# A change to a kernel

A Trainium2 kernel in raw Bass. Each change is traced through the code before it is run; then its result is given, and at the end why.

## The inputs

From the reference program:

~~~python
kernel_name = 'mk_macaron_d2_jaxref_r8_2c658b'
~~~

The reference program's inputs, by name, type and shape:

~~~text
L0_attn_x: float32 [8, 512, 128]
L0_attn_ln_gamma: float32 [128]
L0_attn_ln_beta: float32 [128]
L0_attn_in_proj_w: float32 [128, 512]
L0_attn_conv_w: float32 [256, 4]
L0_attn_conv_b: float32 [256]
L0_attn_x_proj_w: float32 [256, 40]
L0_attn_dt_proj_w: float32 [8, 256]
L0_attn_dt_proj_b: float32 [256]
L0_attn_A_log: float32 [256, 16]
L0_attn_D: float32 [256]
L0_attn_out_proj_w: float32 [256, 128]
L0_attn_glu_w: float32 [128, 256]
L0_attn_glu_b: float32 [256]
L0_ffn_W_gate: float32 [128, 8]
L0_ffn_W1: float32 [8, 128, 512]
L0_ffn_b1: float32 [8, 512]
L0_ffn_W2: float32 [8, 512, 128]
L0_ffn_b2: float32 [8, 128]
L1_attn_Wqkv: float32 [384, 128]
L1_attn_bqkv: float32 [384]
L1_attn_Wout: float32 [128, 128]
L1_attn_bout: float32 [128]
L1_ffn_w1s: float32 [128, 512]
L1_ffn_w2s: float32 [128, 512]
L1_ffn_w3s: float32 [512, 128]
L1_ffn_W1: float32 [8, 128, 512]
L1_ffn_W2: float32 [8, 128, 512]
L1_ffn_W3: float32 [8, 512, 128]
L1_ffn_Wg: float32 [128, 8]
~~~

## The kernel

This version passes the check below. Parts that the changes do not touch are left out, as marked.

~~~python
from contextlib import ExitStack
import numpy as np
import concourse.bass as bass
from concourse import mybir
F32 = mybir.dt.float32
F32R = mybir.dt.float32r
ALU = mybir.AluOpType
ACT = mybir.ActivationFunctionType
AX = mybir.AxisListType
NSEQ, SEQ, D = 8, 512, 128
P = 128
NT = SEQ // P
EPS = 1e-5
E = 8
HID = 512
HC = HID // P
# ... lines 17 to 26 left out
class Sems:
    def __init__(self, nc, ctx):
        self.nc, self.ctx = nc, ctx
        self.sem = {e: ctx.enter_context(nc.semaphore("done_" + e)) for e in ENGINES}
        self.at = {e: HEADROOM for e in ENGINES}
        self.started = False
    def dma(self, name, start):
        self.sem[name] = self.ctx.enter_context(self.nc.semaphore("dma_" + name))
        self.at[name] = start
class Steps:
    def __init__(self):
        self.steps = []
    def add(self, engine, name, emit, after=()):
        self.steps.append((engine, name, emit, after.split() if isinstance(after, str) else list(after), False))
    def dma(self, name, emit, after="", engine="sp"):
        self.steps.append((engine, name, emit, after.split(), True))
def run(nc, sems, before=None, loop=None, count=0, after=None):
    parts = [(p, n) for p, n in ((before, 1), (loop, count), (after, 1)) if p is not None]
    place, new, at = {}, [], dict(sems.at)
    per_part = []
    for part, n in parts:
        per, base = {}, {}
        looped = part is loop
        for engine, name, _, _, is_dma in part.steps:
            assert name not in place, name
            if is_dma:
                if name not in sems.sem:
                    sems.dma(name, 0 if engine == "pool" else HEADROOM)
                    at[name] = sems.at[name]
# ... lines 56 to 67 left out
    new_engines, sems.started = not sems.started, True
    def emit_all(part, n, per, engine, eng, i):
        waited = {}
        for who, name, emit, after_, is_dma in part.steps:
            if who != engine:
                continue
            for a in after_:
                what, _, lag = a.partition("@")
                s, k, looped, base = place[what]
# ... lines 77 to 85 left out
                eng.wait_ge(sems.sem[s], i * per[s] + value if inside else value)
            emit(eng, i).then_inc(sems.sem[name if is_dma else engine], 16 if is_dma else 1)
    def stream(engine):
        def body(eng):
            if new_engines:
                eng.sem_inc(sems.sem[engine], HEADROOM)
            if engine == "sp":
                for n in new:
                    eng.sem_inc(sems.sem[n], HEADROOM)
# ... lines 95 to 100 left out
            if engine == "sp":
                for part, _ in parts:
                    for s in part.steps:
                        if s[4]:
                            eng.wait_ge(sems.sem[s[1]], at[s[1]])
# ... lines 106 to 112 left out
    sems.at.update(at)
# ... lines 114 to 133 left out
def layernorm(st, n, src, dst, T, after, write_after=""):
# ... lines 135 to 154 left out
    return dict(stats=sb("stats", [P, NT, 6]), mv=sb("mv", [P, NT, 2]), sd=sb("sd", [P, NT]), rs=sb("rs", [P, NT]), tick=sb("tick", [P, 1]))
def transposes(out, src, ident, n=NT):
# ... lines 157 to 161 left out
def split_load(st, name, dram, raw, hi, lo, free=""):
# ... lines 163 to 165 left out
def three(eng, out, ahi, alo, bhi, blo, start, stop, skip=False):
    eng.matmul(out, ahi, bhi, start=start, stop=False, skip_group_check=skip)
    eng.matmul(out, ahi, blo, start=False, stop=False, skip_group_check=skip)
    return eng.matmul(out, alo, bhi, start=False, stop=stop, skip_group_check=skip)
def ffn(nc, sems, C, bank, xin, xout, w, gated):
    NE = E + 1 if gated else E
    NU = 2 if gated else 1
    with ExitStack() as ctx:
        def sb(name, shape, dt=F32):
            return ctx.enter_context(nc.sbuf_tensor(name + w["tag"], shape, dt))
        T = ln_tiles(sb)
        T["eps"] = C["eps"]
        up_hi = [sb(f"up_hi{u}", [P, NE, HID], F32R) for u in range(NU)]
        up_lo = [sb(f"up_lo{u}", [P, NE, HID], F32R) for u in range(NU)]
# ... lines 180 to 197 left out
        NR = 2
        gel = [sb(f"gel{r}", [P, SEQ]) for r in range(NR)] if gated else None
        hf = [sb(f"hf{r}", [P, SEQ]) for r in range(NR)]
        h_hi = [sb(f"h_hi{r}", [P, SEQ], F32R) for r in range(NR)]
        h_lo = [sb(f"h_lo{r}", [P, SEQ], F32R) for r in range(NR)]
        HB = bank[0:4]
        YB = bank[4:6]
        TB, GB = bank[6], bank[7]
        st = Steps()
# ... lines 207 to 271 left out
        pre = Steps()
        prep(pre, 0, 0, 0)
        pre.steps = [(a, b, c, d + ((["wg.lo"] + ([] if gated else ["b1"])) if b == "p0.gate" else []), f) for a, b, c, d, f in pre.steps]
        st.steps += pre.steps
        run(nc, sems, before=st)
        loop = Steps()
        for q in range(2):
# ... lines 279 to 304 left out
            def up(j, q=q):
                e, c = jobs[j]
                def emit(eng, i):
                    for u in range(NU):
                        s = slice(c * P, (c + 1) * P)
                        x = three(eng, HB[(j % nb) * NU + u][:], up_hi[u][:, e, s], up_lo[u][:, e, s], xT_hi[q][:], xT_lo[q][:], True, True)
                    return x
                name = f"h{q}.last" if j == len(jobs) - 1 else f"h{q}.{j}"
                main.add("pe", name, emit, px + " " + rd(j, nb))
                r = j % NR
                hn = name
                if gated:
                    main.add("act", f"g{q}.{j}", lambda eng, i: eng.activation(gel[r][:], HB[(j % nb) * NU][:], ACT.Gelu), hn + " " + nm("f", j, NR))
                    main.add("dve", f"f{q}.{j}", lambda eng, i: eng.tensor_tensor(hf[r][:], gel[r][:], HB[(j % nb) * NU + 1][:], ALU.mult), f"g{q}.{j} " + nm("l", j, NR))
                    main.add("act", f"i{q}.{j}", lambda eng, i: eng.copy(h_hi[r][:], hf[r][:]), f"f{q}.{j} " + nm("y", j, NR))
                else:
                    b = b1[:, e, c:c + 1]
                    main.add("act", f"f{q}.{j}", lambda eng, i: eng.activation(hf[r][:], HB[j % nb][:], ACT.Relu, bias=b), hn + " " + nm("l", j, NR))
                    main.add("act", f"i{q}.{j}", lambda eng, i: eng.activation(h_hi[r][:], HB[j % nb][:], ACT.Relu, bias=b), nm("y", j, NR))
                main.add("dve", f"l{q}.{j}", lambda eng, i: eng.tensor_tensor(h_lo[r][:], hf[r][:], h_hi[r][:].bitcast(F32), ALU.subtract), f"i{q}.{j} f{q}.{j} " + nm("y", j, NR))
            def rd(j, nb):
                return nm("f" if gated else "i", j, nb)
            def down(j, q=q):
                e, c = jobs[j]
                r = j % NR
                Y = YB[e % 2]
                def emit(eng, i):
                    for k in range(NT):
                        t = slice(k * P, (k + 1) * P)
                        x = three(eng, Y[:, t], h_hi[r][:, t], h_lo[r][:, t], dn_hi[:, e, c, :], dn_lo[:, e, c, :],
                                  c == 0 and k == 0, c == HC - 1 and k == NT - 1, skip=True)
                    return x
                free = ""
                if c == 0:
                    ee = e - 2
                    if ee >= 0:
                        free = f"a{q}.{ee}"
                    else:
                        ee = NE + ee
                        if NE % 2:
                            ee = NE - 1 if e % 2 == 0 else NE - 2
                        free = (f"acc{1 - q}.last" if ee == NE - 1 else f"a{1 - q}.{ee}") + ("@1" if q == 0 else "")
                main.add("pe", f"y{q}.{j}", emit, f"l{q}.{j} i{q}.{j} " + free)
                if c == HC - 1:
                    def accum(eng, i):
                        for k in range(NT):
                            x = eng.scalar_tensor_tensor(acc[q][:, k, :], Y[:, k * P:(k + 1) * P], mk[q][:, k, e:e + 1], acc[q][:, k, :], ALU.mult, ALU.add)
                        return x
                    prev = (f"acc{q}.x" + ("" if gated else f" b{q}.acc")) if e == 0 else f"a{q}.{e - 1}"
                    main.add("dve", f"acc{q}.last" if e == NE - 1 else f"a{q}.{e}", accum, f"y{q}.{j} {pn} " + prev)
            LEAD = 2
# ... lines 356 to 367 left out
        run(nc, sems, loop=loop, count=NSEQ // 2)
def consts(nc, sems, sb):
    C = dict(ident=sb("ident", [P, P]), eps=sb("eps", [P, 1]), one=sb("one", [P, 1]), pow2=sb("pow2", [P, E]))
    st = Steps()
    st.add("pool", "c.id0", lambda eng, i: eng.memset(C["ident"][:], 0.0))
    st.add("pool", "c.id", lambda eng, i: eng.affine_select(out=C["ident"][:], in_=C["ident"][:], compare_op=ALU.not_equal, fill=1.0,
                                                          base=0, pattern=[[-1, P]], channel_multiplier=1), "c.id0")
# ... lines 375 to 381 left out
    run(nc, sems, before=st)
    return C
def ffn0_weights(a):
    return dict(tag="_f0", up=[lambda e: a["L0_ffn_W1"][e]], down=lambda e: a["L0_ffn_W2"][e].rearrange("(c p) d -> p c d", p=P),
                gate=a["L0_ffn_W_gate"], b1=a["L0_ffn_b1"].rearrange("e (c p) -> (e c) p", p=P), b2=a["L0_ffn_b2"])
def ffn1_weights(a):
    def pick(shared, routed):
        return lambda e: a[routed][e] if e < E else a[shared]
    return dict(tag="_f1", up=[pick("L1_ffn_w1s", "L1_ffn_W1"), pick("L1_ffn_w2s", "L1_ffn_W2")],
                down=lambda e: pick("L1_ffn_w3s", "L1_ffn_W3")(e).rearrange("(c p) d -> p c d", p=P), gate=a["L1_ffn_Wg"])
def mamba(nc, sems, C, bank, xin, xout, a):
    with ExitStack() as ctx:
        def sb(name, shape, dt=F32):
            return ctx.enter_context(nc.sbuf_tensor(name + "_m", shape, dt))
        def two(name, shape, dt=F32):
            return [sb(name + str(p), shape, dt) for p in range(2)]
        T = ln_tiles(sb)
# ... lines 399 to 420 left out
        hT = sb("hT", [P, SEQ])
# ... lines 422 to 442 left out
        st = Steps()
        row = lambda ap: ap.rearrange("(h p) -> h p", p=P)
# ... lines 445 to 454 left out
        for k, (w, at, o0) in enumerate([(w_b, 0, RANK), (w_b, 32, RANK), (w_c, 0, RANK + NST), (w_c, 32, RANK + NST)]):
# ... lines 456 to 465 left out
        for k, off in enumerate((0, 32)):
            st.add("pool", f"z5{k}", lambda eng, i, off=off: eng.affine_select(
                out=sel_f[:], in_=sel_f[:], compare_op=ALU.not_equal, fill=1.0, base=-off, pattern=[[-1, NST], [0, P]],
                channel_multiplier=1), "z4" if k == 0 else "z50")
# ... lines 470 to 475 left out
                    x = eng.tensor_scalar(diag[:, h, k, :], C["ident"][:], conv_w[:, h, k:k + 1], None, ALU.mult)
            return x
        st.add("dve", "diag", taps, "mw7")
        def prep(st, par, ahead, q):
            n = f"p{q}"
            last = lambda name: "" if ahead == 0 else name
            back = "@1" if q == 1 else ""
# ... lines 483 to 492 left out
            for c in range(2 * NH):
                nm = f"{n}.in{c}"
                X = SX[(c + 1) % 2]
                before = f"{n}.h" if c < 2 else f"{n}.e{c - 2}"
                st.add("pe", nm, lambda eng, i, X=X, c=c: eng.matmul(X[:], w_in[:, c * P:(c + 1) * P], hT[:], start=True, stop=True),
                       before + f" {n}.h" + ("" if c else last(f" {prev}.v1{back}")))
                if c < NH:
                    st.add("act", f"{n}.e{c}", lambda eng, i, X=X, c=c: eng.copy(xi[:, c, TAPS - 1:], X[:]), nm + last(f" {prev}.conv{c}{back}"))
# ... lines 501 to 503 left out
            st.add("act", n + ".z1", lambda eng, i: eng.copy(T["actick"][:], C["eps"][:]), f"{n}.in3")
            for h in range(NH):
                X = SX[(h + 1) % 2]
# ... lines 507 to 520 left out
            st.add("act", n + ".dtr.s", lambda eng, i: eng.copy(dtr[:], SX[0][0:RANK, :]), n + ".dtr " + last(f"{prev}.dt1{back}"))
            for k, (w, dst) in enumerate(((w_b, bp), (w_c, cp))):
                X = SX[(k + 1) % 2]
                st.add("pe", f"{n}.bc{k}", proj(X, w, 64), f"{n}.u0 {n}.u1" + (f" {n}.dtr.s" if k else ""))
                st.add("act", f"{n}.sph{k}", lambda eng, i, X=X, dst=dst: eng.copy(dst[q][:], X[0:64, :]), f"{n}.bc{k} " + free)
                st.add("dve", f"{n}.spl{k}", lambda eng, i, X=X, dst=dst: eng.tensor_tensor(dst[q][32:64, :], X[32:64, :], dst[q][32:64, :].bitcast(F32), ALU.subtract),
                       f"{n}.sph{k}")
            for h in range(NH):
                X = SX[(h + 1) % 2]
# ... lines 530 to 532 left out
                vold = f" {n}.sp{h - 1}" if h else last(f" {prev}.sp1{back}")
# ... lines 534 to 538 left out
                st.add("dve", f"{n}.du{h}", lambda eng, i, h=h: eng.tensor_tensor(du[q][:, h, :], dt[q][:, h, :], u[q][:, h, :], ALU.mult), f"{n}.sp{h}")
        T["actick"] = sb("actick", [P, 1])
        pre = Steps()
        prep(pre, 0, 0, 0)
        needs = {"p0.h": ["cols"], "p0.in0": ["mw0"], "p0.u0": ["cols"], "p0.e0": ["z3"], "p0.conv0": ["diag"], "p0.dtr": ["mw1"],
                 "p0.bc0": ["mx0", "mx1", "mx2", "mx3"], "p0.dt0": ["mw2"], "p0.T": ["cols"], "p0.v0": ["cols"]}
        st.steps += [(e, nm, f, list(af) + needs.get(nm, []), d) for e, nm, f, af, d in pre.steps]
        run(nc, sems, before=st)
        loop = Steps()
        for q in range(2):
            main, side = Steps(), Steps()
# ... lines 550 to 552 left out
            def nm(kind, j, dj, total):
                k = j - dj
                return f"{kind}{q}.{k}" if k >= 0 else f"{kind}{1 - q}.{k + total}" + ("@1" if q == 0 else "")
# ... lines 556 to 560 left out
            def ysum(j, q=q):
                n, h = jobs[j]
                y_free = "" if n else (f"yd{1 - q}.{h}" + ("@1" if q == 0 else ""))
                main.add("pe", f"ys{q}.{j}", lambda eng, i: eng.matmul(SY[h][:], C["ident"][:], ph[j % 3][:], start=n == 0, stop=n == NST - 1,
                                                                    skip_group_check=True),
                         f"ph{q}.{j} " + y_free)
            for j, (n, h) in enumerate(jobs):
# ... lines 568 to 575 left out
                main.add("dve", f"db{q}.{j}", (lambda n, h, j, q: lambda eng, i: eng.tensor_tensor(db[j % 2][:], du[q][:, h, :], SB[n % 2][:], ALU.mult))(n, h, j, q),
                         f"bc{q}.{n}")
                main.add("dve", f"hs{q}.{j}", (lambda j: lambda eng, i: eng.tensor_tensor_scan(hs[j % 2][:], da[j % RA][:], db[j % 2][:], 0.0, ALU.mult, ALU.add))(j),
                         f"da{q}.{j} db{q}.{j}")
                main.add("dve", f"ph{q}.{j}", (lambda n, j: lambda eng, i: eng.tensor_tensor(ph[j % 3][:], hs[j % 2][:], SC[n % 2][:], ALU.mult))(n, j),
                         f"hs{q}.{j} " + nm("ys", j, 3, NJ))
# ... lines 582 to 585 left out
            for h in range(NH):
                main.add("dve", f"yd{q}.{h}", (lambda h, q: lambda eng, i: eng.scalar_tensor_tensor(y2[h][:], u[q][:, h, :], cols[:, DV + h:DV + h + 1], SY[h][:], ALU.mult, ALU.add))(h, q),
                         f"ys{q}.{NJ - NH + h} op{1 - q}{other}")
                main.add("dve", f"y2{q}.{h}", (lambda h, q: lambda eng, i: eng.tensor_tensor(y2[h][:], y2[h][:], sz[q][:, h, :], ALU.mult))(h, q), f"yd{q}.{h}")
# ... lines 590 to 594 left out
            main.add("act", f"gT{q}", lambda eng, i: eng.activation(gT[:], SB[0][:], ACT.Gelu), f"op{q} gl{1 - q}{other}")
# ... lines 596 to 602 left out
            for k2 in range(2):
# ... lines 604 to 606 left out
                main.add("dve", f"go{q}.{k2}", (lambda G, k2, q: lambda eng, i: eng.tensor_tensor(o[q][:, 2 * k2:2 * k2 + 2, :], G[:, :, 0:D], sg[:, 2 * k2:2 * k2 + 2, :], ALU.mult))(G, k2, q),
# ... lines 608 to 612 left out
            head = Steps()
            head.steps = main.steps[4:cut]
            loop.steps += main.steps[:4] + merge(head, side).steps + main.steps[cut:]
        fix = {"bc0.0": ["fin1@1", "gT1@1"], "bc1.0": ["fin0", "gT0"], "bc0.1": ["fin1@1"], "bc1.1": ["fin0"]}
        loop.steps = [(e, nm, f, list(af) + fix.get(nm, []), d) for e, nm, f, af, d in loop.steps]
        run(nc, sems, loop=loop, count=NSEQ // 2)
def attention(nc, sems, C, bank, xin, xout, a):
    NB = SEQ // QB
    KP = SEQ + 2 * PAD
    BB = 4
    HB = NB // 2
    VW = HG * HD + 1
    with ExitStack() as ctx:
        def sb(name, shape, dt=F32):
            return ctx.enter_context(nc.sbuf_tensor(name + "_a", shape, dt))
        T = ln_tiles(sb)
        T["eps"] = C["eps"]
# ... lines 630 to 639 left out
        two = lambda name, shape: [sb(name + str(p), shape) for p in range(2)]
        qd = [[sb(f"qd{p}{g}", [P, NB, HG, QB]) for g in range(HG)] for p in range(2)]
        kT = [[sb(f"kT{p}{g}", [P, KP]) for g in range(HG)] for p in range(2)]
        vb = two("vb", [KW, NB, HG, VW])
        s = two("s", [P, NB, KW])
        mx = two("mx", [P, NB])
        pT = [sb(f"pT{r}", [KW, BB, P]) for r in range(3)]
        rc = two("rc", [P, HB])
        o1 = two("o1", [P, HB, HG * HD])
        oT = sb("oT", [P, SEQ])
        o = two("o", [P, NT, D])
        BS, BT, BO, BZ, BX = bank[0:2], bank[2:4], bank[4], bank[5], bank[6:8]
        st = Steps()
# ... lines 653 to 665 left out
        st.add("pe", "bT", lambda eng, i: eng.transpose(BX[0][:, 0:2 * HG], b_rows[:], C["ident"][0:2 * HG, 0:2 * HG]), "mv0 mv1")
# ... lines 667 to 673 left out
        def quadrants(name, emit, after):
            for r in range(HG):
                last = r == HG - 1
                st.add("pool", name if last else f"{name}.{r}", lambda eng, i, r=r: emit(eng, r, slice(32 * r, 32 * r + 32)), after if r == 0 else f"{name}.{r - 1}")
        quadrants("m3", lambda eng, r, p: eng.affine_select(out=band[p, :], in_=band[p, :], compare_op=ALU.is_ge, fill=-1e30, base=0,
                                                          pattern=[[1, KW]], channel_multiplier=-1), "m2")
        quadrants("m4", lambda eng, r, p: eng.affine_select(out=band[p, :], in_=band[p, :], compare_op=ALU.is_ge, fill=-1e30, base=WIN - 1,
                                                          pattern=[[-1, KW]], channel_multiplier=1), "m3")
        quadrants("m5", lambda eng, r, p: eng.memset(own[p, HD * r:HD * r + HD], 1.0), "m4")
        quadrants("m6", lambda eng, r, p: eng.affine_select(out=fold[p, :], in_=fold[p, :], compare_op=ALU.not_equal, fill=1.0, base=0,
                                                          pattern=[[-1, QB]], channel_multiplier=1), "m5")
# ... lines 685 to 700 left out
        def prep(st, par, ahead, q):
            n = f"p{q}"
            last = lambda name: "" if ahead == 0 else name
            back = "@1" if q == 1 else ""
            prev = f"p{1 - q}"
            free = last(f"s.last{q}" + back)
            vfree = last(f"ot{q}.{HG - 1}.1" + back)
            st.dma(n + ".x", lambda eng, i: eng.dma_start(xp[:], tokens(xin, group_of(i, par, ahead))), last(f"{prev}.ln.out{back}"))
            layernorm(st, n + ".ln", xp, xn, T, n + ".x", last(f"{prev}.T{back}"))
            st.add("pe", n + ".T", transposes(BX[0], xn, C["ident"]), n + ".ln.out " + last(f"{prev}.v2{back}"))
            st.add("act", n + ".xT", lambda eng, i: eng.copy(xT[:, PAD:PAD + SEQ], BX[0][:]), n + ".T " + last(f"{prev}.vm3{back}"))
            units = [(w, g) for g in range(HG) for w in (0, 1)]
            readers = [n + ".xT", last(f"{prev}.v3{back}")]
            for k, (w, g) in enumerate(units):
                X = BX[k % 2]
                W = (w_q, w_k)[w]
                st.add("pe", f"{n}.m{k}", lambda eng, i, X=X, W=W, g=g: eng.matmul(X[:], W[:, g, :], xT[:, PAD:PAD + SEQ], start=True, stop=True),
                       f"{n}.xT {readers[k % 2]}")
                bias = b_cols[:, w * HG + g:w * HG + g + 1]
                if w == 0:
                    def evac(eng, i, X=X, g=g):
                        for r in range(HG):
                            p = slice(32 * r, 32 * r + 32)
# ... lines 724 to 730 left out
            for k in range(NB // 4):
                X = BX[k % 2]
                def vals(eng, i, X=X, k=k):
                    for j in range(4):
                        b = 4 * k + j
                        keys = slice(b * QB, b * QB + KW)
# ... lines 737 to 740 left out
                st.add("act", f"{n}.v{k}", lambda eng, i, X=X, k=k: eng.copy(vb[q][:, 4 * k:4 * k + 4, :, 0:VW - 1], X[0:KW, :].rearrange("p (b g c) -> p b g c", b=4, g=HG)),
                       f"{n}.vm{k} " + vfree)
                readers[k % 2] = f"{n}.v{k}"
        pre = Steps()
        prep(pre, 0, 0, 0)
        needs = {"p0.m0": ["mx0", "mx1", "m8"], "p0.e0": ["b_cols", "mq"], "p0.e1": ["b_cols", "m9"], "p0.vm0": ["mw0", "mw2", "v1", "m8"], "p0.v0": ["m9"]}
        st.steps += [(e, nm, f, list(af) + needs.get(nm, []), d) for e, nm, f, af, d in pre.steps]
        run(nc, sems, before=st)
        loop = Steps()
        scale = float(1.0 / np.sqrt(np.float32(HD)))
        for q in range(2):
            main, side = Steps(), Steps()
            w1 = "" if q else "@1"
            ready = f"p{q}.e6{w1} p{q}.e7{w1}"
            main.dma(f"ox{q}", (lambda q: lambda eng, i: eng.dma_start(o[q][:], tokens(xin, group_of(i, q))))(q), f"st{q}@1")
            def before(g, kind):
                return f"{kind.format(q=q, g=g - 1)}" if g else f"{kind.format(q=1 - q, g=HG - 1)}{w1}"
            def before2(g, kind):
                return kind.format(q=q, g=g - 2) if g >= 2 else kind.format(q=1 - q, g=HG + g - 2) + w1
            def scores(g, q=q):
                S, M = s[g % 2], mx[g % 2]
                for c in range(NB // BB):
                    X = BS[c % 2]
# ... lines 764 to 768 left out
                    prev = f"sm{q}.{g}.{c - 2}" if c >= 2 else before(g, "sm{q}.{g}." + str(c + 2))
                    name = f"s.last{q}" if (g, c) == (HG - 1, NB // BB - 1) else f"sc{q}.{g}.{c}"
                    main.add("pe", name, mm, f"{ready} {prev}")
                    main.add("dve", f"sm{q}.{g}.{c}", lambda eng, i, X=X, c=c: eng.scalar_tensor_tensor(
                        S[:, c * BB:(c + 1) * BB, :], X[:, 0:BB * KW].rearrange("p (b k) -> p b k", k=KW), scale, band[:, None, :].to_broadcast([P, BB, KW]), ALU.mult, ALU.add),
                        name + " " + before2(g, "pt{q}.{g}.3"))
                main.add("dve", f"mx{q}.{g}", lambda eng, i: eng.reduce_max(M[:], S[:], AX.X), f"sm{q}.{g}.3")
                main.add("dve", f"sb{q}.{g}", lambda eng, i: eng.tensor_tensor(S[:], S[:], M[:, :, None].to_broadcast([P, NB, KW]), ALU.subtract), f"mx{q}.{g}")
                main.add("act", f"ex{q}.{g}", lambda eng, i: eng.activation(S[:], S[:], ACT.Exp), f"sb{q}.{g}")
            def outputs(g, q=q):
                S = s[g % 2]
                for c in range(NB // BB):
                    k = g * (NB // BB) + c
                    X, W = BT[c % 2], pT[k % 3]
                    def tr(eng, i, X=X, c=c):
                        for j in range(BB):
                            x = eng.transpose(X[0:KW, j * P:(j + 1) * P], S[:, c * BB + j, :], C["ident"][:])
                        return x
                    prev = f"pe{q}.{g}.{c - 2}" if c >= 2 else before(g, "pe{q}.{g}." + str(c + 2))
                    main.add("pe", f"pt{q}.{g}.{c}", tr, f"ex{q}.{g} {prev} op{1 - q}.r{w1}")
                    kk = k - 3
                    old = f"pv{q}.{kk // 4}.{kk % 4}" if kk >= 0 else f"pv{1 - q}.{(kk + 16) // 4}.{(kk + 16) % 4}{w1}"
                    main.add("act", f"pe{q}.{g}.{c}", lambda eng, i, X=X, W=W: eng.copy(W[:].rearrange("p b q -> p (b q)"), X[0:KW, :]), f"pt{q}.{g}.{c} {old}")
                    h = c // 2
                    def pv(eng, i, W=W, c=c):
                        for j in range(BB):
                            b = c * BB + j
                            at = (b % HB) * VW
                            x = eng.matmul(BO[:, at:at + VW], W[:, j, :], vb[q][:, b, g, :], start=True, stop=True)
                        return x
                    bo = (f"on{q}.{g}.0" if h else before(g, "on{q}.{g}.1"))
                    main.add("pe", f"pv{q}.{g}.{c}", pv, f"pe{q}.{g}.{c} {bo}")
                    if c % 2:
                        O = BO[:, 0:HB * VW].rearrange("p (b c) -> p b c", c=VW)
                        R, Z = rc[h], o1[h]
                        zold = before(g, "ot{q}.{g}." + str(h))
                        main.add("dve", f"rc{q}.{g}.{h}", lambda eng, i, O=O, R=R: eng.reciprocal(R[:], O[:, :, VW - 1]), f"pv{q}.{g}.{c}")
                        main.add("dve", f"on{q}.{g}.{h}", lambda eng, i, O=O, R=R, Z=Z: eng.tensor_tensor(Z[:], O[:, :, 0:VW - 1], R[:, :, None].to_broadcast([P, HB, HG * HD]), ALU.mult),
                                 f"rc{q}.{g}.{h} {zold}")
                        main.add("dve", f"om{q}.{g}.{h}", lambda eng, i, Z=Z: eng.tensor_tensor(Z[:], Z[:], own[:, None, :].to_broadcast([P, HB, HG * HD]), ALU.mult),
                                 f"on{q}.{g}.{h}")
                        def ot(eng, i, Z=Z, h=h):
                            for j in range(HB):
                                b = h * HB + j
                                x = eng.matmul(BZ[32 * g:32 * g + 32, b * QB:(b + 1) * QB], Z[:, j, :], fold[:], start=True, stop=True)
                            return x
                        main.add("pe", f"ot{q}.{g}.{h}", ot, f"om{q}.{g}.{h} oc{1 - q}{w1}")
            scores(0)
            for g in range(HG):
                if g + 1 < HG:
                    scores(g + 1)
                outputs(g)
            main.add("act", f"oc{q}", lambda eng, i: eng.copy(oT[:], BZ[:]), f"ot{q}.{HG - 1}.1 op{1 - q}{w1}")
            def proj(eng, i):
                for k in range(NT):
                    t = slice(k * P, (k + 1) * P)
                    eng.matmul(BT[0][:, t], oT[:, t], w_o[:], start=True, stop=False)
                    x = eng.matmul(BT[0][:, t], ones[:], b_o[:], start=False, stop=True)
                return x
            main.add("pe", f"op{q}", proj, f"oc{q} pe{q}.{HG - 1}.2")
            main.add("dve", f"op{q}.r", (lambda q: lambda eng, i: eng.tensor_tensor(o[q][:], o[q][:], BT[0][:].rearrange("p (k d) -> p k d", d=D), ALU.add))(q), f"op{q} ox{q}")
            main.dma(f"st{q}", (lambda q: lambda eng, i: eng.dma_start(tokens(xout, group_of(i, q)), o[q][:]))(q), f"op{q}.r")
            prep(side, q, 1, 1 - q)
# ... lines 832 to 851 stand in the diff
        U32, I32 = mybir.dt.uint32, mybir.dt.int32
        two = lambda name, shape, dt=F32: [sb(name + str(p), shape, dt) for p in range(2)]
        T = ln_tiles(sb)
        T["eps"] = C["eps"]
        up_hi = [sb(f"up_hi{u}", [P, E + 1, HID], F32R) for u in range(NU)]
        up_lo = [sb(f"up_lo{u}", [P, E + 1, HID], F32R) for u in range(NU)]
        dn = sb("dn", [P, E + 1, HC, D])
        wg = sb("wg", [P, E])
        raw = [sb(f"raw{r}", [P, HID]) for r in range(3)]
        xp, xn, xT = two("xp", [P, NT, D]), two("xn", [P, NT, D]), sb("xT", [P, SEQ])
        xn_all = sb("xn_all", [P, TILES, D])
        lg = sb("lg", [P, TILES, E])
        mx, ge, wt, v1 = sb("mx", [P, TILES]), sb("ge", [P, TILES, E]), sb("wt", [P, TILES, E]), sb("v1", [P, TILES])
        oh, ohr = sb("oh", [P, TILES, E]), sb("ohr", [P, TILES * E], F32R)
        tri, one_r = sb("tri", [P, P], F32R), sb("one_r", [P, P], F32R)
        tri_f, one_f = sb("tri_f", [P, P]), sb("one_f", [P, E * TILES])
# ... lines 868 to 879 stand in the diff
        st.dma("wg", lambda eng, i: eng.dma_start(wg[:], w["gate"]))
        last, n = ["", "", ""], 0
        for u in range(NU):
            for e in range(E + 1):
                r = n % 3
                hi, lo = up_hi[u][:, e, :], up_lo[u][:, e, :]
                st.dma(f"w{n}", (lambda r, u, e: lambda eng, i: eng.dma_start(raw[r][:], w["up"][u](e)))(r, u, e), last[r], engine="pool" if False else "act_q" if False else "sp")
                st.add("pool", f"w{n}.hi", (lambda r, hi: lambda eng, i: eng.tensor_copy(hi, raw[r][:]))(r, hi), f"w{n}")
                st.add("pool", f"w{n}.lo", (lambda r, hi, lo: lambda eng, i: eng.tensor_tensor(lo, raw[r][:], hi.bitcast(F32), ALU.subtract))(r, hi, lo), f"w{n}.hi")
                last[r] = f"w{n}.lo"
                n += 1
        weights = st
        st = Steps()
        st.dma("wg", lambda eng, i: eng.dma_start(wg[:], w["gate"]))
        for q in range(2):
            w1 = "" if q else "@1"
            loop.dma(f"x{q}", (lambda q: lambda eng, i: eng.dma_start(xp[q][:], tokens(xin, group_of(i, q))))(q), f"ln{q}.out@1")
            layernorm(loop, f"ln{q}", xp[q], xn[q], T, f"x{q}", f"T{q}@1 xs{q}@1 keep{q}@1")
            loop.dma(f"xs{q}", (lambda q: lambda eng, i: eng.dma_start(tokens(xs[XS_SHARED * P:, :], group_of(i, q)), xn[q][:]))(q), f"ln{q}.out")
            loop.add("act", f"keep{q}", (lambda q: lambda eng, i: eng.copy(xn_all[:, bass.ds((i * 2 + q) * NT, NT), :], xn[q][:]))(q), f"ln{q}.out")
            loop.add("pe", f"T{q}", transposes(HB[q], xn[q], C["ident"]), f"ln{q}.out xc{q}@1")
            loop.add("act", f"xc{q}", (lambda q: lambda eng, i: eng.copy(xT[:], HB[q][:]))(q), f"T{q} gt{1 - q}{w1}")
            def gate(eng, i, q=q):
                for k in range(NT):
                    x = eng.matmul(HT[q][:, k * E:(k + 1) * E], xT[:, k * P:(k + 1) * P], wg[:], start=True, stop=True)
                return x
            loop.add("pe", f"gt{q}", gate, f"xc{q} lg{q}@1 wg")
            loop.add("dve", f"lg{q}", (lambda q: lambda eng, i: eng.tensor_copy(lg[:, bass.ds((i * 2 + q) * NT, NT), :], HT[q][:, 0:NT * E].rearrange("p (k e) -> p k e", e=E)))(q), f"gt{q}")
        rt = Steps()
        every = lambda ap, n: ap[:, :, None].to_broadcast([P, TILES, n])
        pow2 = C["pow2"][:, None, :].to_broadcast([P, TILES, E])
        chain = [""]
        def dve(name, emit, extra=""):
            rt.add("dve", name, emit, f"{chain[0]} {extra}")
            chain[0] = name
        tt = lambda out, a, b, op: (lambda eng, i: eng.tensor_tensor(out, a, b, op))
        dve("r.max", lambda eng, i: eng.reduce_max(mx[:], lg[:], AX.X), "lg0 lg1")
        dve("r.ge", tt(ge[:], lg[:], every(mx, E), ALU.is_ge))
        dve("r.wt", tt(wt[:], ge[:], pow2, ALU.mult))
        dve("r.v1", lambda eng, i: eng.reduce_sum(v1[:], wt[:], AX.X))
        dve("r.st", tt(wt[:], every(v1, E), pow2, ALU.is_ge))
        dve("r.o0", lambda eng, i: eng.tensor_copy(oh[:, :, 0:1], wt[:, :, 0:1]))
        dve("r.oh", tt(oh[:, :, 1:E], wt[:, :, 1:E], wt[:, :, 0:E - 1], ALU.subtract))
        dve("r.ohr", lambda eng, i: eng.tensor_copy(ohr[:], oh[:].rearrange("p t e -> p (t e)")))
        rt.add("pe", "r.rank", lambda eng, i: eng.matmul(XB[:, 0:TILES * E], tri[:], ohr[:], start=True, stop=True), "r.ohr t.tri")
        rt.add("pe", "r.tot", lambda eng, i: eng.matmul(YB[:, 0:TILES * E], one_r[:], ohr[:], start=True, stop=True), "r.ohr t.one")
        dve("r.t", lambda eng, i: eng.tensor_copy(tot[:], YB[:, 0:TILES * E].rearrange("p (t e) -> p e t", e=E)), "r.tot")
        flat = lambda t: t[:].rearrange("p e t -> p (e t)")
        dve("r.cum", lambda eng, i: eng.tensor_tensor_scan(flat(cum), one_f[:], flat(tot), 0.0, ALU.mult, ALU.add), "t.onef")
        dve("r.exc", tt(exc[:], cum[:], tot[:], ALU.subtract))
        dve("r.cnt", tt(cnt[:], cum[:, :, TILES - 1], exc[:, :, 0], ALU.subtract))
        dve("r.many", tt(many[:], cnt[:, :, None].to_broadcast([P, E, TILES]), steps128[:, None, :].to_broadcast([P, E, TILES]), ALU.is_gt), "t.s128")
        dve("r.ntl", lambda eng, i: eng.reduce_sum(ntl[:], many[:], AX.X))
        dve("r.tc", lambda eng, i: eng.tensor_tensor_scan(tcum[:], one_f[:, 0:E], ntl[:], 0.0, ALU.mult, ALU.add))
        dve("r.b0", tt(base[:], tcum[:], ntl[:], ALU.subtract))
        dve("r.b1", lambda eng, i: eng.tensor_scalar(base[:], base[:], float(P), float(XS_ROUTED * P), ALU.mult, ALU.add))
        dve("r.b2", tt(base[:], base[:], exc[:, :, 0], ALU.subtract))
        dve("r.pos", tt(exc[:], exc[:], base[:, :, None].to_broadcast([P, E, TILES]), ALU.add))
        dve("r.row", tt(wt[:], XB[:, 0:TILES * E].rearrange("p (t e) -> p t e", e=E), exc[:].rearrange("p e t -> p t e"), ALU.add), "r.rank")
# ... lines 939 to 945 stand in the diff
        tb.add("pool", "t.0", lambda eng, i: eng.memset(tri_f[:], 1.0))
        tb.add("pool", "t.1", lambda eng, i: eng.affine_select(out=tri_f[:], in_=tri_f[:], compare_op=ALU.is_gt, fill=0.0, base=0, pattern=[[1, P]], channel_multiplier=-1), "t.0")
        tb.add("pool", "t.tri", lambda eng, i: eng.tensor_copy(tri[:], tri_f[:]), "t.1")
# ... lines 949 to 955 stand in the diff
        for c in range(E + 1):
# ... lines 957 to 1020 stand in the diff
        acc, sh = xp, xn
        for g in range(NSEQ):
            q = g % 2
            for k in range(NT):
                t = g * NT + k
                fin.dma(f"sc{t}", (lambda t: lambda eng, i: eng.indirect_dma_start(
                    xn_all[:, t, :], None, ys[:, :], bass.IndirectOffsetOnAxis(slot[:, t:t + 1], 0)))(t), engine="pool")
            old = f"fo{g - 2}" if g >= 2 else ""
            fin.dma(f"fx{g}", (lambda g, q: lambda eng, i: eng.dma_start(acc[q][:], tokens(xin, g)))(g, q), old)
            fin.dma(f"fs{g}", (lambda g, q: lambda eng, i: eng.dma_start(sh[q][:], tokens(ys[XS_SHARED * P:, :], g)))(g, q), f"fb{g - 2}" if g >= 2 else "")
            fin.add("dve", f"fa{g}", (lambda g, q: lambda eng, i: eng.scalar_tensor_tensor(acc[q][:], sh[q][:], 0.5, acc[q][:], ALU.mult, ALU.add))(g, q), f"fx{g} fs{g}")
            rows = xn_all[:, g * NT:(g + 1) * NT, :]
            fin.add("dve", f"fb{g}", (lambda rows, q: lambda eng, i: eng.scalar_tensor_tensor(acc[q][:], rows, 0.5, acc[q][:], ALU.mult, ALU.add))(rows, q),
                    f"fa{g} " + " ".join(f"sc{g * NT + k}" for k in range(NT)))
            fin.dma(f"fo{g}", (lambda g, q: lambda eng, i: eng.dma_start(tokens(xout, g), acc[q][:]))(g, q), f"fb{g}")
        run(nc, sems, before=fin)
NAMES = ["L0_attn_x", "L0_attn_ln_gamma", "L0_attn_ln_beta", "L0_attn_in_proj_w", "L0_attn_conv_w", "L0_attn_conv_b",
         "L0_attn_x_proj_w", "L0_attn_dt_proj_w", "L0_attn_dt_proj_b", "L0_attn_A_log", "L0_attn_D", "L0_attn_out_proj_w",
# ... lines 1039 to 1042 left out
def program(nc, a, out):
    with ExitStack() as ctx:
        sems = Sems(nc, ctx)
        C = consts(nc, sems, lambda name, shape, dt=F32: ctx.enter_context(nc.sbuf_tensor(name, shape, dt)))
        bank = [ctx.enter_context(nc.psum_tensor(f"bank{b}", [P, SEQ], F32)) for b in range(8)]
        x = [a["L0_attn_x"]] + [nc.dram_tensor(f"x{k}", [NSEQ * SEQ, D], F32, kind="Internal").ap() for k in range(1, 6)] + [out]
        xs = nc.dram_tensor("xs", [XS_TILES * P, D], F32, kind="Internal").ap()
        ys = nc.dram_tensor("ys", [XS_TILES * P, D], F32, kind="Internal").ap()
        clear_rows(nc, sems, xs)
        f0, f1 = ffn0_weights(a), ffn1_weights(a)
        ffn(nc, sems, C, bank, x[0], x[1], f0, gated=False)
        mamba(nc, sems, C, bank, x[1], x[2], a)
        ffn(nc, sems, C, bank, x[2], x[3], f0 | {"tag": "_f0b"}, gated=False)
        ffn1(nc, sems, C, bank, x[3], x[4], f1, xs, ys)
        attention(nc, sems, C, bank, x[4], x[5], a)
        ffn1(nc, sems, C, bank, x[5], x[6], f1 | {"tag": "_f1b"}, xs, ys)
def kernel(**inputs):
# ... lines 1060 to 1063 left out
    for name in NAMES:
        v = np.asarray(inputs[name])
        if name == "L0_attn_x":
            v = v.reshape(NSEQ * SEQ, D)
        if name in TRANSPOSED:
            v = v.T
        v = np.ascontiguousarray(v)
        arrays["in_" + name] = v
        a[name] = nc.dram_tensor("in_" + name, v.shape, mybir.dt.from_np(v.dtype), kind="ExternalInput").ap()
    out = nc.dram_tensor("out_0", [NSEQ * SEQ, D], F32, kind="ExternalOutput").ap()
    program(nc, a, out)
    r = run_bass_kernel_spmd(nc, [arrays], core_ids=[0])
    return r.results[0]["out_0"].reshape(NSEQ, SEQ, D)
~~~

## The check

Each version is built for the chip and then run in the instruction-level simulator with its race detector on. The run must end, and the outputs must be finite and agree with the reference within bounds. A version can fail by a data race, a semaphore race, a deadlock, NaN or inf, wrong values, a read of memory that it has not written, or a refusal by the build. The simulator fills memory that was never written with NaN and refuses most reads of bytes that still belong to an earlier tile.

## Change 1, to the kernel above

~~~diff
--- before.py
+++ after.py
@@ -832,20 +832,21 @@
             loop.steps += merge(main, side).steps
         run(nc, sems, loop=loop, count=NSEQ // 2)
 RT = NSEQ * NT + E
-XS_SHARED, XS_ROUTED = 1, NSEQ * NT + 2
-XS_TILES = XS_ROUTED + RT + 1
+XS_SHARED, XS_ROUTED = 2, NSEQ * NT + 4
+XS_TILES = XS_ROUTED + RT
 TILES = NSEQ * NT
+CLEAR = 4
 def clear_rows(nc, sems, xs):
     with ExitStack() as ctx:
-        zero = ctx.enter_context(nc.sbuf_tensor("zero", [P, 5, D], F32))
+        zero = ctx.enter_context(nc.sbuf_tensor("zero", [P, CLEAR, D], F32))
         st = Steps()
         st.add("pool", "c.zero", lambda eng, i: eng.memset(zero[:], 0.0))
-        for k in range(XS_TILES // 5):
-            st.dma(f"w{k}", (lambda k: lambda eng, i: eng.dma_start(xs[k * 5 * P:(k + 1) * 5 * P, :].rearrange("(k p) d -> p k d", p=P), zero[:]))(k), "c.zero")
-        assert XS_TILES % 5 == 0
+        for k in range(XS_TILES // CLEAR):
+            st.dma(f"w{k}", (lambda k: lambda eng, i: eng.dma_start(xs[k * CLEAR * P:(k + 1) * CLEAR * P, :].rearrange("(k p) d -> p k d", p=P), zero[:]))(k), "c.zero")
+        assert XS_TILES % CLEAR == 0
         run(nc, sems, before=st)
 def ffn1(nc, sems, C, bank, xin, xout, w, xs, ys):
-    NU = 2
+    NU, U = 2, 4
     with ExitStack() as ctx:
         def sb(name, shape, dt=F32):
             return ctx.enter_context(nc.sbuf_tensor(name + w["tag"], shape, dt))
@@ -868,12 +869,14 @@
         tot, cum, exc = sb("tot", [P, E, TILES]), sb("cum", [P, E, TILES]), sb("exc", [P, E, TILES])
         cnt, ntl, tcum, base = sb("cnt", [P, E]), sb("ntl", [P, E]), sb("tcum", [P, E]), sb("base", [P, E])
         steps128 = sb("steps128", [P, TILES])
-        tile_no = sb("tile_no", [1, RT + 4])
+        tile_no = sb("tile_no", [1, RT])
         many = sb("many", [P, E, TILES])
         slot_f, slot = sb("slot_f", [P, TILES]), sb("slot", [P, TILES], U32)
-        te_f, te_c, te = sb("te_f", [1, RT + 4]), sb("te_c", [1, RT + 4, E - 1]), sb("te", [1, RT + 4], I32)
-        xg = two("xg", [P, D])
-        x_hi, x_lo = two("x_hi", [P, P], F32R), two("x_lo", [P, P], F32R)
+        te_f, te_c, te = sb("te_f", [1, RT]), sb("te_c", [1, RT, E - 1]), sb("te", [1, RT], I32)
+        four = lambda name, shape, dt=F32: [sb(name + str(p), shape, dt) for p in range(U)]
+        xg = four("xg", [P, D])
+        x_hi, x_lo = four("x_hi", [P, P], F32R), four("x_lo", [P, P], F32R)
+        te_tab = sb("te_tab", [1, RT // U + 1, 2 * U], I32)
         gel, hf, hT, yb = two("gel", [P, HID]), two("hf", [P, HID]), two("hT", [P, HID]), two("yb", [P, D])
         HB, HT, XB, YB = bank[0:4], bank[4:6], bank[6], bank[7]
         st, loop = Steps(), Steps()
@@ -939,7 +942,7 @@
         dve("r.own", tt(wt[:], wt[:], oh[:], ALU.mult))
         dve("r.sum", lambda eng, i: eng.reduce_sum(slot_f[:], wt[:], AX.X))
         dve("r.slot", lambda eng, i: eng.tensor_copy(slot[:], slot_f[:]))
-        dve("r.te", tt(te_c[:], tile_no[:, :, None].to_broadcast([1, RT + 4, E - 1]), tcum[0:1, None, 0:E - 1].to_broadcast([1, RT + 4, E - 1]), ALU.is_ge), "t.no")
+        dve("r.te", tt(te_c[:], tile_no[:, :, None].to_broadcast([1, RT, E - 1]), tcum[0:1, None, 0:E - 1].to_broadcast([1, RT, E - 1]), ALU.is_ge), "t.no")
         dve("r.tf", lambda eng, i: eng.reduce_sum(te_f[:], te_c[:], AX.X))
         dve("r.ti", lambda eng, i: eng.tensor_copy(te[:], te_f[:]))
         tb = Steps()
@@ -949,7 +952,7 @@
         tb.add("pool", "t.onef", lambda eng, i: eng.memset(one_f[:], 1.0))
         tb.add("pool", "t.one", lambda eng, i: eng.tensor_copy(one_r[:], one_f[:, 0:P]), "t.onef")
         tb.add("pool", "t.s128", lambda eng, i: eng.iota(steps128[:], [[P, TILES]], base=0, channel_multiplier=0, allow_small_or_imprecise_dtypes=True), "t.one")
-        tb.add("pool", "t.no", lambda eng, i: eng.iota(tile_no[:], [[1, RT + 4]], base=0, channel_multiplier=0, allow_small_or_imprecise_dtypes=True), "t.s128")
+        tb.add("pool", "t.no", lambda eng, i: eng.iota(tile_no[:], [[1, RT]], base=0, channel_multiplier=0, allow_small_or_imprecise_dtypes=True), "t.s128")
         tb.steps += st.steps
         wl = Steps()
         wl.steps = [s for s in weights.steps if s[1] != "wg"]
@@ -957,64 +960,95 @@
             wl.dma(f"wd{c}", (lambda c: lambda eng, i: eng.dma_start(dn[:, c, :, :], w["down"](c)))(c))
         wl.steps += rt.steps
         run(nc, sems, before=tb, loop=loop, count=NSEQ // 2, after=wl)
+        LEAD = dict(ld=-4, T=-2, xh=-2, xl=-2, up=0, g=0, f=0, ht=1, hc=1, dn=2, yc=2, st=2)
         def tile_loop(region, tiles, expert, alongside):
-            pre, loop = Steps(), Steps()
-            row = lambda t: bass.ds(t * P, P) if not isinstance(t, int) else slice(t * P, t * P + P)
-            for t in range(2):
-                pre.dma(f"x.{t}", (lambda t: lambda eng, i: eng.dma_start(xg[t][:], xs[row(region + t), :]))(t))
-            pre.add("pe", "T.", lambda eng, i: eng.transpose(XB[:, 0:P], xg[0][:], C["ident"][:]), "x.0")
-            pre.add("act", "xh.", lambda eng, i: eng.copy(x_hi[0][:], XB[:, 0:P]), "T.")
-            pre.add("dve", "xl.", lambda eng, i: eng.tensor_tensor(x_lo[0][:], XB[:, 0:P], x_hi[0][:].bitcast(F32), ALU.subtract), "xh.")
-            pre.add("dve", "f.", lambda eng, i: eng.memset(hf[1][:], 0.0))
-            for q in range(2):
-                o = 1 - q
-                w1 = "" if q else "@1"
-                j = lambda i, d: i * 2 + (q + d)
-                def load(eng, i, q=q):
-                    return eng.dma_start(xg[q][:], xs[bass.ds(((i * 2 + (q + 2)) % tiles) * P + region * P, P), :])
-                loop.dma(f"ld{q}", load, f"T{o}{w1} T.")
-                def up(eng, i, q=q):
+            pre, loop, post = Steps(), Steps(), Steps()
+            regs = {}
+            def ref(h, *wanted):
+                out = []
+                for kind, d in wanted:
+                    back = -((h + d + LEAD[kind]) // U)
+                    assert back >= 0
+                    out.append(f"{kind}{(h + d) % U}" + (f"@{back}" if back else ""))
+                return " ".join(out)
+            def turn_in(part, name, t, after):
+                part.add("pe", f"{name}T{t}", lambda eng, i: eng.transpose(XB[:, 0:P], xg[t][:], C["ident"][:]), after[0])
+                part.add("act", f"{name}xh{t}", lambda eng, i: eng.copy(x_hi[t][:], XB[:, 0:P]), f"{name}T{t} " + after[1])
+                part.add("dve", f"{name}xl{t}", lambda eng, i: eng.tensor_tensor(x_lo[t][:], XB[:, 0:P], x_hi[t][:].bitcast(F32), ALU.subtract), f"{name}xh{t}")
+            def turn_hidden(part, name, h, after):
+                t, r = (h - 1) % U, (h - 1) % 2
+                def ht(eng, i):
+                    for c in range(HC):
+                        x = eng.transpose(HT[r][:, c * P:(c + 1) * P], hf[r][:, c * P:(c + 1) * P], C["ident"][:])
+                    return x
+                part.add("pe", f"{name}ht{t}", ht, after[0])
+                part.add("act", f"{name}hc{t}", lambda eng, i: eng.copy(hT[r][:], HT[r][:]), f"{name}ht{t} " + after[1])
+            def down(part, name, h, row, after):
+                t, r = (h - 2) % U, h % 2
+                def dn_(eng, i):
                     if expert is None:
-                        r = eng.value_load(te[0:1, bass.ds(i * 2 + q, 1)], min_val=0, max_val=E - 1)
-                        W = lambda t: t[:, bass.ds(r, 1), :].rearrange("p a n -> p (a n)")
+                        x0 = regs["down"][h]
+                        W = lambda c: dn[:, bass.ds(x0, 1), c, :].rearrange("p a n -> p (a n)")
+                    else:
+                        W = lambda c: dn[:, expert, c, :]
+                    for c in range(HC):
+                        x = eng.matmul(YB[:, 0:D], hT[r][:, c * P:(c + 1) * P], W(c), start=c == 0, stop=c == HC - 1)
+                    return x
+                part.add("pe", f"{name}dn{t}", dn_, after[0])
+                part.add("dve", f"{name}yc{t}", lambda eng, i: eng.tensor_copy(yb[r][:], YB[:, 0:D]), f"{name}dn{t} " + after[1])
+                part.dma(f"{name}st{t}", lambda eng, i: eng.dma_start(ys[row(i), :], yb[r][:]), f"{name}yc{t}")
+            def experts(eng, at, lo, n):
+                if expert is None:
+                    _, r = nc.values_load_multi_w_load_instructions(te_tab[0:1, at, lo:lo + n], engines=(mybir.EngineType.PE,), min_val=0, max_val=E - 1)
+                    return list(r)
+            for t in range(U):
+                pre.dma(f"p.ld{t}", (lambda t: lambda eng, i: eng.dma_start(xg[t][:], xs[(region + t) * P:(region + t + 1) * P, :]))(t))
+            turn_in(pre, "p.", 0, ("p.ld0", ""))
+            turn_in(pre, "p.", 1, ("p.ld1 p.xl0", ""))
+            pre.add("dve", "p.f", lambda eng, i: eng.memset(hf[1][:], 0.0))
+            pre.add("dve", "p.h", lambda eng, i: eng.memset(hT[0][:], 0.0))
+            for h in range(U):
+                r = h % 2
+                def up(eng, i, h=h, r=r):
+                    if expert is None:
+                        if h == 0:
+                            x = experts(eng, i, 0, 2 * U)
+                            regs.update(up=x[:U], down=x[U:])
+                        e = regs["up"][h]
+                        W = lambda t: t[:, bass.ds(e, 1), :].rearrange("p a n -> p (a n)")
                     else:
                         W = lambda t: t[:, expert, :]
                     for u in range(NU):
-                        x = three(eng, HB[2 * q + u][:], x_hi[q][:], x_lo[q][:], W(up_hi[u]), W(up_lo[u]), True, True)
+                        x = three(eng, HB[2 * r + u][:], x_hi[h][:], x_lo[h][:], W(up_hi[u]), W(up_lo[u]), True, True)
                     return x
-                loop.add("pe", f"up{q}", up, f"xl{o}{w1} xl. f{q}@1")
-                loop.add("act", f"g{q}", (lambda q: lambda eng, i: eng.activation(gel[q][:], HB[2 * q][:], ACT.Gelu))(q), f"up{q} f{q}@1")
-                loop.add("dve", f"f{q}", (lambda q: lambda eng, i: eng.tensor_tensor(hf[q][:], gel[q][:], HB[2 * q + 1][:], ALU.mult))(q), f"g{q} ht{o}{w1}")
-                def ht(eng, i, o=o):
-                    for c in range(HC):
-                        x = eng.transpose(HT[o][:, c * P:(c + 1) * P], hf[o][:, c * P:(c + 1) * P], C["ident"][:])
-                    return x
-                loop.add("pe", f"ht{q}", ht, f"f{o}{w1} f. hc{q}@1")
-                loop.add("act", f"hc{q}", (lambda o: lambda eng, i: eng.copy(hT[o][:], HT[o][:]))(o), f"ht{q} dn{q}@1")
-                loop.add("pe", f"T{q}", (lambda o: lambda eng, i: eng.transpose(XB[:, 0:P], xg[o][:], C["ident"][:]))(o), f"ld{o}{w1} x.1 xl{o}{w1}")
-                loop.add("act", f"xh{q}", (lambda o: lambda eng, i: eng.copy(x_hi[o][:], XB[:, 0:P]))(o), f"T{q} up{o}{w1}")
-                loop.add("dve", f"xl{q}", (lambda o: lambda eng, i: eng.tensor_tensor(x_lo[o][:], XB[:, 0:P], x_hi[o][:].bitcast(F32), ALU.subtract))(o), f"xh{q}")
-                def down(eng, i, q=q, o=o):
-                    if expert is None:
-                        r = eng.value_load(te_prev[0:1, bass.ds(i * 2 + q, 1)], min_val=0, max_val=E - 1)
-                        W = lambda c: dn[:, bass.ds(r, 1), c, :].rearrange("p a n -> p (a n)")
-                    else:
-                        W = lambda c: dn[:, expert, c, :]
-                    for c in range(HC):
-                        x = eng.matmul(YB[:, 0:D], hT[o][:, c * P:(c + 1) * P], W(c), start=c == 0, stop=c == HC - 1)
-                    return x
-                loop.add("pe", f"dn{q}", down, f"hc{q} yc{o}{w1}")
-                loop.add("dve", f"yc{q}", (lambda o: lambda eng, i: eng.tensor_copy(yb[o][:], YB[:, 0:D]))(o), f"dn{q} st{q}@1")
-                loop.dma(f"st{q}", (lambda q, o: lambda eng, i: eng.dma_start(ys[bass.ds(i * 2 * P + (q - 1 + region) * P, P), :], yb[o][:]))(q, o), f"yc{q}")
+                loop.add("pe", f"up{h}", up, "p.xl1 " + ref(h, ("xl", 0), ("f", -2)))
+                loop.add("act", f"g{h}", (lambda r: lambda eng, i: eng.activation(gel[r][:], HB[2 * r][:], ACT.Gelu))(r), ref(h, ("up", 0), ("f", -2)))
+                loop.add("dve", f"f{h}", (lambda r: lambda eng, i: eng.tensor_tensor(hf[r][:], gel[r][:], HB[2 * r + 1][:], ALU.mult))(r), ref(h, ("g", 0), ("ht", -2)))
+                turn_in(loop, "", (h + 2) % U, (ref(h, ("ld", 2), ("xl", 1)) + f" p.ld{(h + 2) % U} p.xl1", ref(h, ("up", -2))))
+                loop.dma(f"ld{h}", (lambda h: lambda eng, i: eng.dma_start(xg[h][:], xs[bass.ds(((i * U + (h + 4)) % tiles) * P + region * P, P), :]))(h),
+                         ref(h, ("T", 0)) + " p.T1")
+                turn_hidden(loop, "", h, (ref(h, ("f", -1), ("hc", -3)) + " p.f", ref(h, ("dn", -3))))
+                down(loop, "", h, (lambda h: lambda i: bass.ds(i * U * P + (h - 2 + region) * P, P))(h), (ref(h, ("hc", -2), ("yc", -3)) + " p.h", ref(h, ("st", -4))))
+            end = lambda k: slice((region + tiles - k) * P, (region + tiles - k + 1) * P)
+            turn_hidden(post, "e.", U, ("f3 hc1", "dn1"))
+            def last_experts(eng, i):
+                if expert is None:
+                    regs["down"] = dict(zip((U, U + 1), experts(eng, slice(RT // U, RT // U + 1), U, 2)))
+                return eng.transpose(XB[:, 0:P], xg[0][:], C["ident"][:])
+            post.add("pe", "e.regs", last_experts, "xl1 ld0")
+            down(post, "e.", U, lambda i: end(2), ("hc2 yc1", "st0"))
+            down(post, "e.", U + 1, lambda i: end(1), ("e.hc3 e.yc2", "st1"))
             pre.steps += alongside.steps
-            run(nc, sems, before=pre, loop=loop, count=tiles // 2 + 1)
-        te_prev = sb("te_prev", [1, RT + 4], I32)
+            run(nc, sems, before=pre, loop=loop, count=tiles // U, after=post)
         sc = Steps()
         for t in range(TILES):
             sc.dma(f"sc{t % 8}.{t}" if False else f"sc{t}", (lambda t: lambda eng, i: eng.indirect_dma_start(
                 xs[:, :], bass.IndirectOffsetOnAxis(slot[:, t:t + 1], 0), xn_all[:, t, :], None))(t), engine="pool")
-        sc.add("dve", "te.0", lambda eng, i: eng.memset(te_prev[:, 0:1], 0))
-        sc.add("dve", "te.1", lambda eng, i: eng.tensor_copy(te_prev[:, 1:RT + 4], te[:, 0:RT + 3]), "te.0")
+        by_slot = te[:].rearrange("o (n u) -> o n u", u=U)
+        sc.add("dve", "te.0", lambda eng, i: eng.memset(te_tab[:], 0))
+        sc.add("dve", "te.1", lambda eng, i: eng.tensor_copy(te_tab[:, 0:RT // U, 0:U], by_slot), "te.0")
+        sc.add("dve", "te.2", lambda eng, i: eng.tensor_copy(te_tab[:, 0:RT // U, U + 2:2 * U], by_slot[:, :, 0:2]), "te.1")
+        sc.add("dve", "te.3", lambda eng, i: eng.tensor_copy(te_tab[:, 1:RT // U + 1, U:U + 2], by_slot[:, :, 2:4]), "te.2")
         tile_loop(XS_SHARED, TILES, E, sc)
         tile_loop(XS_ROUTED, RT, None, Steps())
         fin = Steps()
~~~

### Trace

1. The hunks, in order.
- Regions: `XS_SHARED, XS_ROUTED = 2, NSEQ * NT + 4`, `XS_TILES = XS_ROUTED + RT`, with `xs` cleared in chunks of `CLEAR`.
- Tiles: `xg`, `x_hi` and `x_lo` become four deep. `te_tab` `[1, 11, 8]` is new, and `tile_no`, `te_f`, `te_c`, `te` shrink to RT.
- `r.te` and `t.no` follow the new length.
- `tile_loop` is unrolled by four, with a prologue (`p.`) and an epilogue (`e.`). It uses HB, HT, XB, YB and the DMA semaphores `p.ld0..3`, `ld0..3`, `st0..3`, `e.st2`, `e.st3`.
- `te_prev` goes, and `te.0` to `te.3` fill `te_tab`.

2. Regions. RT = 32+8 = 40, XS_ROUTED = 36, XS_TILES = 76. 76/4 = 19 chunks, so the assert holds. `xs[XS_SHARED*P:, :]` has 74 tiles, as before (75-1). Routed tiles need at most 39 of 40, since a sum of eight ceilings over 32 full tiles adds at most 7. The routed base uses `XS_ROUTED * P`, so every slot lies below row 76*128.

3. Store rows. `(h - 2 + region)` at i=0, h=0 and h=1 gives shared tiles 0 and 1 as waste and routed tiles 34 and 35 as waste. The shared results occupy 2..33, so neither waste store hits a result. At i=7, h=3 the shared row is relative tile 29. `end(2)` and `end(1)` give 30 and 31. For routed, i=9 ends at 37 and the epilogue writes 38 and 39. Every tile is covered once.

4. Meaning of `ref`. A kind for tile t is issued at position t+LEAD and named t%4. For `ref(0, ("ld",2))`: (0+2-4)//4 = -1, so `ld2@1`. For h=2 it is `ld0` of the same trip, and `ld0` is issued at h=0. The largest lag over all uses is 1: `hc,-3` gives (h-2)//4, `st,-4` gives (h-2)//4, `dn,-3` gives (h-1)//4. The assert on `back` holds, and no same-trip name points ahead of its position.

5. Input side. Can `ld{h}` overwrite `xg[h]` too early? It loads tile h+4 and waits `ref(h, ("T",0)) + " p.T1"`. At i=0, h=0 that is p.T1, which follows p.T0 on PE. At h=2 it is this trip's `T2`, issued at h=0 after `p.ld2`. This closes. `xh` for tile h+2 rewrites `x_hi[(h+2)%4]`, last read by up of tile h-2, and waits `ref(h, ("up",-2))`. `xl` follows `xh`. T rewrites XB after `xl` of tile h+1, and that xl followed its xh, so both readers are finished.

6. Up side. `up` waits `xl` of its tile and `f` of tile h-2. HB[2r] is read by g and HB[2r+1] by f, and f waits g. `gel[r]` is rewritten after `f,-2`. `hf[r]` is rewritten after `ht,-2`, issued at position h-1. All close.

7. Hidden side, first trip. h=0: `ht3` reads `hf[1]`, written by `p.f`, and `hc3` fills hT[1]. `dn2` reads hT[0], written by `p.h` and waited for. h=1: `dn3` reads hT[1] after `hc3`; `hc0` writes hT[0] after `dn2` (ref(1,("dn",-3)): name 2, lag 0). No unwritten bytes are read, and the waste output is a product with zeros. HT[r] is rewritten after `hc` of tile h-3, its last reader. YB is rewritten after `yc` of tile h-3. `yb[r]` is rewritten after `st` of tile h-4.

8. Middle trip, i=5 routed. up takes tiles 20..23, T takes 22..25, ld takes 24..27 and dn takes 18..21. At h=0 `dn2` waits `hc2@1`, which is tile 18 at position 3 of trip 4. Correct. On trip 9 `ld` takes tiles 40..43 modulo 40, that is 0..3, inside the region.

9. Epilogue. `e.ht3` reads hf[1] after `f3`; HT[1] is free after `hc1`. `e.hc3` writes hT[1] after `dn1`, its last reader. `e.dn2` uses hT[0] after `hc2` and YB after `yc1`; `e.yc2` waits `st0`, the previous use of yb[0]. `e.dn3` waits `e.hc3 e.yc2`, and `e.yc3` waits `st1`. `e.regs` transposes xg[0] into XB after `xl1 ld0`, so XB is free and the last load into xg[0] has landed.

10. Could `p.ld0` of the routed run overwrite xg[0] while the shared run's `e.regs` reads it? `p.ld0` has no wait of its own. The sp queue first waits `e.yc3` to issue `e.st3`; that followed `e.dn3`, which stands after `e.regs` on PE. The Trainium skill's tensor engine page says matmuls start and end in program order, so the read has finished. The same chain covers `p.f` and `p.h`: DVE passed `e.yc3`, after `e.ht3` and `e.dn2`.

11. Expert table. `te.1`: row n, columns 0:4 = te[4n..4n+3]. `te.2`: columns 6:8 = te[4n], te[4n+1]. `te.3`: row n+1, columns 4:6 = te[4n+2], te[4n+3]. For trip i, down at h needs tile 4i+h-2: columns 4,5 give 4i-2 and 4i-1, and columns 6,7 give 4i and 4i+1. Row 0 columns 4:6 hold the memset zero. Row 10 columns 4:6 give te[38], te[39], used by `e.dn2` and `e.dn3` through keys 4 and 5. Values are at most 7, since `te_c` has seven terms.

12. Who orders the PE read of `te_tab`? The shared run's prologue contains te.0 to te.3, each waiting for the one before. PE later waits on larger DVE counts in that run (`xl`, `f`), so the routed run's loads are ordered. `te.1` reads `te` after waiting `te.0`, which follows `r.ti` on DVE.

13. Register loads. `experts` runs inside `up0`, PE's first step of a trip, so `regs["down"]` exists before `dn2` is emitted. Eight values stay live over a trip, where one was loaded per use before. `te_tab[0:1, at, lo:lo + n]` uses the bare loop index in the loop and `slice(10, 11)` in the epilogue. Whether the builder takes both forms, and how many PE registers it has, is not decided by printed code.

14. Resources. Growth in SBUF is 1024 B (xg) plus 2048 B (x_hi, x_lo) plus 352 B, less about 336 B. The large tiles are 73728 for up, 18432 for dn, 16384 for xn_all and 13312 for gel, hf, hT and yb; with the rest this is near 160 KiB, below the usable 208 KiB. Semaphores: w18, p.ld0..3, ld2, ld3, st2, st3, e.st2, e.st3 are 11 new names, and `x.0`, `x.1` go, a net of 9. Names in this phase come to about 108 with the engines. Those of the other phases are partly left out, so the total stays open.

15. The `run` lines that turn a lag and a post reference into a value are left out. `wl` already waits `lg0 lg1` from an `after` part, so the form exists; lag 1 with 16 PE steps per trip is smaller than attention's loops.

16. Weighing. No ordering hole, wrong row or unwritten read was found. The riskiest new access is the routed `p.ld0` onto xg[0], closed by `e.st3` waiting for `e.yc3`. What remains is build risk: register pressure, the index forms and the semaphore total. The forecast is a pass.

Verdict before the run: it passes the check (chance of passing: 77 in 100).

### Result

The version passed the check.

## Why change 1 passed

A near version failed with a data race:

~~~text
PsumBankConflict: PSUM bank conflict (core 0): PE WRITE(bank6) and the earlier Activation READ(bank6) both use PSUM bank 6, partitions 0-31, and nothing orders them: the earlier instruction is Activation instruction #1710 and engine PE is only synchronized with Activation instructions through #1709.
Prior Instruction I-9646 : ACT TensorCopy wait:S[done_pe]>=R[Activation_tmp_9643] out=[dt.float32r@x_hi1_f1_set:[[128, 128], [1, 128]]] in=[dt.float32@bank6_set:[[512, 128], [1, 128]]]  update:S[done_act]++1
[cut]
~~~

From that version to this one:

~~~diff
--- before.py
+++ after.py
@@ -1036,5 +1036,5 @@
                     regs["down"] = dict(zip((U, U + 1), experts(eng, slice(RT // U, RT // U + 1), U, 2)))
                 return eng.transpose(XB[:, 0:P], xg[0][:], C["ident"][:])
-            post.add("pe", "e.regs", last_experts, "xl3 ld0")
+            post.add("pe", "e.regs", last_experts, "xl1 ld0")
             down(post, "e.", U, lambda i: end(2), ("hc2 yc1", "st0"))
             down(post, "e.", U + 1, lambda i: end(1), ("e.hc3 e.yc2", "st1"))
~~~

The weakest place is the extra PE write in the epilogue: `last_experts` transposes `xg[0]` into `XB`, which is bank 6.

In the last trip the final user of `XB` is `turn_in` at h=3, with t=(3+2)%4=1. `T1` writes the bank, `xh1` reads it on ACT, and `xl1` reads it on DVE after waiting for `xh1`. Waiting for `xl1` therefore covers both readers, and `"xl1 ld0"` does that.

The near version waited for `xl3`, which is issued at h=1, two turns earlier. Its message names a PE write of bank 6 against the earlier ACT read that fills `x_hi1_f1_set`, which is `xh1`. It says PE is synchronized only through #1709, while the read is #1710. Likely #1709 is `g3`, reached through `f3`, which `e.ht3` waits for; `g3` stands just before `xh1` on ACT.

The deciding rule is in the message and in the Trainium skill's PSUM page: two engines on one bank and quadrant must be ordered.

The other reuses hold through `ref`, whose lags are 0 or 1, and through epilogue waits such as `hc2 yc1` and `st1`.

On a chip. No chip run of this version is shown, and a pass in the simulator leaves that open.

The trace in hindsight. The forecast was right. Step 9 decided it: "`e.regs` transposes xg[0] into XB after `xl1 ld0`, so XB is free". That is exactly the wait which the near version lacked, though step 9 did not spell out that `xl1` also covers the ACT read by `xh1`. Step 16 ranked the routed `p.ld0` as the riskiest access, while the near version's run shows that the `XB` write depends on a single name. The pass settles for this build the doubts of steps 13 and 14: PE registers, the index forms of `te_tab`, and the semaphore total. Step 15 rested on left-out lines of `run`.

To carry over. When a software-pipelined loop gains an epilogue that writes a PSUM bank again, work out by turn number which tile's step used the bank last in the final trip, and check that the wait names a step that covers the readers on both ACT and DVE.
